# A change to a kernel

A Trainium2 kernel in raw Bass. Each change is traced through the code before it is run; then its result is given, and at the end why.

## The inputs

From the reference program:

~~~python
kernel_name = 'mk_flamingo_gated_d2_seqx_r4_d2bd43'
~~~

The reference program's inputs, by name, type and shape:

~~~text
x: float32 [128, 128, 256]
ctx_1024: float32 [128, 128, 256]
mask_BxSxS2_ik1: int32 [128, 128, 128]
g_xattn: float32 [2]
g_ffn: float32 [2]
L0_ffn_kernel: bfloat16 [256, 256]
L0_ffn_input_scale: float32 [1]
L0_ffn_kernel_scale: float32 [1]
L0_ffn_bias: bfloat16 [256]
L1_xattn_Wq: float32 [256, 256]
L1_xattn_bq: float32 [256]
L1_xattn_Wk: float32 [256, 256]
L1_xattn_bk: float32 [256]
L1_xattn_Wv: float32 [256, 256]
L1_xattn_bv: float32 [256]
L1_xattn_Wo: float32 [256, 256]
L1_xattn_bo: float32 [256]
L1_ffn_weight: float32 [256, 256]
L1_ffn_gamma: float32 [256]
L1_ffn_beta: float32 [256]
~~~

## The kernel

This version passes the check below. Parts that the changes do not touch are left out, as marked.

~~~python
from contextlib import ExitStack
import concourse.bass as bass
from concourse import mybir
FP32 = mybir.dt.float32
BF16 = mybir.dt.bfloat16
I32 = mybir.dt.int32
U32 = mybir.dt.uint32
ALU = mybir.AluOpType
ACT = mybir.ActivationFunctionType
AX = mybir.AxisListType
P = 128
D = 256
H = 16
DH = D // H
G = 4
HG = H // G
DC = D // P
VW = DH + 1
RING = 4
UNROLL = 2 * RING
EPS = 1e-5
SCALE = float(DH) ** -0.5
MASKED = -float(2 ** 100)
ROUND = 1.5 * 2.0 ** 23
# ... lines 25 to 29 left out
EXPONENT = 0x7F800000
QMAX = 127.0
THRESHOLD = 0.7
def build(nc, x, ctx, mask, g_xattn, g_ffn, f8_kernel, in_scale, kernel_scale, f8_bias,
          wq, bq, wk, bk, wv, bv, wo, bo, w_tern, gamma, beta, out):
    NB = x.shape[0]
# ... lines 36 to 39 left out
    def rows(v):
        return v.rearrange("(a n) -> a n", a=1).partition_broadcast(P)
    stack = ExitStack()
    with stack:
        def sb(name, shape, dt):
            return stack.enter_context(nc.sbuf_tensor(name, shape, dt))
        def ps(name, shape, dt):
            return stack.enter_context(nc.psum_tensor(name, shape, dt))
        def sem(name):
            return stack.enter_context(nc.semaphore(name))
        X = sb("X", [P, NB * D], FP32)
# ... lines 51 to 66 left out
        eps_col = sb("eps_col", [P, 2], FP32)
        shift4 = sb("shift4", [P, NB], FP32)
        rstd4 = sb("rstd4", [P, NB], FP32)
        absmax = sb("absmax", [P, NB], FP32)
        U = [sb(f"U{n}", [P, 4, P], FP32)[:, :, :] for n in range(RING)]
        UM = [sb(f"UM{n}", [P, 4, 2, P], FP32)[:, :, :, :] for n in range(RING)]
# ... lines 73 to 80 left out
        V = [sb(f"V{n}", [P, H, VW], FP32) for n in range(RING)]
# ... lines 82 to 90 left out
        nmax = sb("nmax", [P, H], FP32)
        rden = sb("rden", [P, H], FP32)
        attn = sb("attn", [P, D], FP32)
        ff_xy = sb("ff_xy", [P, 2, D], BF16)
# ... lines 95 to 114 left out
        q_eo = [UM[n // 2][:, n % 2 * DC:(n % 2 + 1) * DC, :, :] for n in range(RING)]
        c_x = [a_probs[n // 2][:, n % 2 * HG:(n % 2 + 1) * HG, :].rearrange("p h t -> p (h t)") for n in range(RING)]
        c_f = [UM[n // 2][:, n % 2 * DC:(n % 2 + 1) * DC, :, :] for n in range(RING)]
        c_qT = [t[:, 0:DC, :].rearrange("p c t -> p (c t)").bitcast(BF16).rearrange("p (c b t) -> p c b t", c=DC, b=2)
                for t in U]
        gb_T = sb("gb_T", [P, 2, DC], FP32)
        max_pair = ps("bank_max", [P, 2, HG, P], FP32)
        exp_pair = ps("bank_exp", [P, 2, HG, P], FP32)
        bank_max = [max_pair[:, n, :, :] for n in range(2)]
        bank_exp = [exp_pair[:, n, :, :] for n in range(2)]
# ... lines 125 to 135 left out
        CONSTS = 19
# ... lines 137 to 160 left out
        a_in_out = sem("a_in_out")
        a_masked = sem("a_masked")
        a_v_made = sem("a_v_made")
        a_max_scores = sem("a_max_scores")
# ... lines 165 to 168 left out
        a_scores = sem("a_scores")
        a_probs_made = sem("a_probs_made")
        a_attn_made = sem("a_attn_made")
        a_attn_out = sem("a_attn_out")
        a_attn_back = sem("a_attn_back")
        a_attn_normed = sem("a_attn_normed")
        a_x_added = sem("a_x_added")
        a_fx_made = sem("a_fx_made")
# ... lines 177 to 180 left out
        a_fq_Td = sem("a_fq_Td")
        a_fq_out = sem("a_fq_out")
        a_fy_made = sem("a_fy_made")
        a_y_out = sem("a_y_out")
# ... lines 185 to 229 left out
        A_LO, A_HI = -7, NB + 9
        A_ALONE = NB - 1
        AB = A_ALONE + 7
        B_ALONE = A_HI - AB
        B_LO, B_HI = -7, NB + 8
        def step_of(run, i):
            run(i, i % UNROLL, lambda off: 0 <= i + off < NB)
        def both_passes(run_a, run_b, settle=lambda: None):
            for i in range(A_LO, A_ALONE):
# ... lines 239 to 246 left out
            for i in range(B_ALONE, B_HI):
                step_of(run_b, i)
                if i < 9 or i >= NB - 8:
                    settle()
        def steps_c(run, lo, hi):
            for i in range(lo, hi):
                run(i, i % RING, lambda off: 0 <= i + off < NB // 2)
        def xs(b):
            return X[:, b * D:(b + 1) * D]
        def xs2(b):
            return X[:, b * D:(b + 2) * D]
        x_view = X[:, :].rearrange("p (b n) -> p b n", n=D)
        def col(t, b):
            return t[:, b:b + 1]
        def x_landed(b):
            return x_in[b % UNROLL], 16 * (b // UNROLL + 1)
        def ctx_landed(b, again):
            return ctx_in[b % RING], 16 * (again * NB // RING + b // RING + 1)
        def ctx_T_landed(b):
            return ctx_T_out[b % RING], 16 * (b // RING + 1)
        def upto(n):
            return min(max(n, 0), NB)
        def a_stats_by(i):
            return 2 * upto(i + 6) + 2 * upto(i - 2)
        def b_stats_by(i):
            return 2 * upto(i - 4) + 2 * upto(i + 8)
        def mask_landed(b):
            return mask_in[b % 2], 16 * (b // 2 + 1)
        @block.sync
        def _(sp):
# ... lines 277 to 288 left out
            for n, w in enumerate((wq, wk, wv, wo, w_tern)):
                sp.dma_start(X[:, (NB - 10 + 2 * n) * D:(NB - 8 + 2 * n) * D].rearrange("p (c n) -> p c n", c=DC),
                             w.rearrange("(c p) n -> p c n", p=P)).then_inc(weights_in, 16)
            def step_a(i, k, live):
# ... lines 293 to 304 left out
            def step_b(i, k, live):
                if live(4):
                    if i < 0:
                        sp.wait_ge(a_v_made, NB + i + 1)
                        sp.wait_ge(*ctx_T_landed(NB + i))
                    else:
                        sp.wait_ge(b_v_proj, i + 1)
                    sp.dma_start(a_ctx[k % RING], out_d[:, i + 4, :]).then_inc(ctx_in[k % RING], 16)
                if live(3):
                    if live(1):
                        sp.wait_ge(b_mask_made, i + 2)
                    sp.dma_start(mask_i[(k + 1) % 2], mask_d[:, i + 3, :]).then_inc(mask_in[(k + 1) % 2], 16)
# ... lines 317 to 321 left out
            sp.wait_ge(pass_end, 5)
            for i in range(NB // 2):
                sp.wait_ge(c_x_done, i + 1)
                sp.dma_start(out_d[:, 2 * i:2 * i + 2, :], x_view[:, 2 * i:2 * i + 2, :]).then_inc(stored[i % RING], 16)
            for n in range(RING):
                sp.wait_ge(stored[n], 16 * (NB // 2 // RING))
        @block.gpsimd
        def _(pool):
            own = [0]
            def mine(ins):
                own[0] += 1
                ins.then_inc(pool_own, 1)
            def settle():
                pool.wait_ge(pool_own, own[0])
# ... lines 336 to 350 left out
            def top_of_shift(k2):
                top = a_nmax[:, k2, :].rearrange("p (i b) -> p i b", i=4)
                mine(nc.gpsimd.tensor_copy(sh_v[:, :, :, 0], top))
                settle()
                return nc.gpsimd.tensor_tensor(sh_v[:, :, :, 1], top, sh_v[:, :, :, 0], ALU.subtract)
            def step_a(i, k, live):
                odd = k % 2 == 1
                if odd and (live(3) or live(-5)):
                    s = k // 2 % 2
                    lo, hi = 0 if live(-5) else 2, 4 if live(3) else 2
                    pool.wait_ge(a_stats, a_stats_by(i - 1))
                    mine(nc.gpsimd.tensor_tensor(a_var[:, lo:hi], a_stat[:, s, lo:hi, 1],
# ... lines 363 to 371 left out
                if live(1):
# ... lines 373 to 376 left out
                    nc.gpsimd.tensor_scalar(UM[s][:, :, 1, :], U[s][:, :, :], heads_eo[:, 1:2], 0.0,
                                            ALU.mult, ALU.add).then_inc(a_masked, 1)
                if live(-3):
                    pool.wait_ge(a_attn_normed, i - 2)
                    nc.gpsimd.tensor_tensor(xs(i - 3), xs(i - 3), attn[:, :], ALU.add).then_inc(a_x_added, 1)
                if live(1):
                    nc.gpsimd.tensor_scalar(V[s][:, :, 0:DH], a_ctx[s].rearrange("p (h d) -> p h d", d=DH),
                                            gate[:, 0:1], 0.0, ALU.mult, ALU.add).then_inc(a_v_made, 1)
                if live(0):
# ... lines 386 to 390 left out
            def step_b(i, k, live):
                odd = k % 2 == 1
                s = k // 2 % 2
                if odd and (live(5) or live(-7)):
                    lo, hi = 0 if live(-7) else 2, 4 if live(5) else 2
                    pool.wait_ge(b_stats, b_stats_by(i - 1))
                    mine(nc.gpsimd.tensor_tensor(a_var[:, lo:hi], a_stat[:, s, lo:hi, 1],
                                                 eps_col[:, 0:1].broadcast_to([P, hi - lo]), ALU.add))
                    nc.gpsimd.tensor_tensor(a_shift[:, s, lo:hi], zero_col[:, 0:1].broadcast_to([P, hi - lo]),
                                            a_stat[:, s, lo:hi, 0], ALU.subtract).then_inc(b_stats_got, 1)
                    settle()
                    mine(nc.gpsimd.tensor_tensor(a_rstd[:, s, lo:hi], a_var[:, lo:hi],
                                                 eps_col[:, 1:2].broadcast_to([P, hi - lo]), ALU.pow))
                    settle()
                    if live(-7):
                        mine(nc.gpsimd.tensor_tensor(rstd4[:, i - 7:i - 5], a_rstd[:, s, 0:2],
                                                     zero_col[:, 0:1].broadcast_to([P, 2]), ALU.add))
                        nc.gpsimd.tensor_tensor(shift4[:, i - 7:i - 5], a_shift[:, s, 0:2], a_rstd[:, s, 0:2],
                                                ALU.mult).then_inc(b_n2_ready, 1)
                    if live(5):
                        nc.gpsimd.tensor_tensor(a_shift[:, s, 2:4], a_shift[:, s, 2:4], a_rstd[:, s, 2:4], ALU.mult)\
                          .then_inc(b_n1_made, 1)
                if live(1):
                    if odd:
                        pool.wait_ge(b_qk_made, i + 3)
                    mine(nc.gpsimd.tensor_scalar(k_eo[(k + 1) % 2][:, :, 0, :], kT[(k + 1) % UNROLL], heads_eo[:, 0:1],
                                                 0.0, ALU.mult, ALU.add))
                    nc.gpsimd.tensor_scalar(k_eo[(k + 1) % 2][:, :, 1, :], kT[(k + 1) % UNROLL], heads_eo[:, 1:2], 0.0,
                                            ALU.mult, ALU.add).then_inc(b_masked, 1)
                if live(0):
                    for e in range(2):
                        mine(nc.gpsimd.tensor_scalar(q_eo[k % RING][:, :, e, :], qT[k % RING], heads_eo[:, e:e + 1], 0.0,
                                                     ALU.mult, ALU.add))
                    mine(nc.gpsimd.tensor_tensor(xs(i), xs(i), bo_bc[:, :], ALU.add))
                if live(-7):
                    pool.wait_ge(b_n2_made, i - 6)
                    mine(nc.gpsimd.tensor_tensor(n2[k % 2], n2[k % 2], gamma_bc[:, :], ALU.mult))
                    settle()
                    nc.gpsimd.tensor_tensor(n2[k % 2], n2[k % 2], beta_bc[:, :], ALU.add).then_inc(b_n2_scaled, 1)
                if live(0):
                    pool.wait_ge(b_max_made, i + 1)
                    top_of_shift(k % 2).then_inc(b_shift_made, 1)
# ... lines 433 to 439 left out
        def _(act):
# ... lines 441 to 443 left out
                act.wait_ge(set_w_T, n + 1)
                nc.scalar.activation(wT[n][:, :, :].rearrange("p c n -> p (c n)"), bank_t[n % 2][:, :], ACT.Copy)\
                  .then_inc(set_w_out, 1)
            act.wait_ge(set_w_T, 5)
            nc.scalar.activation(tern[:, :, :].rearrange("p c n -> p (c n)"), bank_t[0][:, :], ACT.Copy)\
              .then_inc(tern_made, 1)
            def attn_copy():
                return nc.scalar.activation(attn_T[:, :, :].rearrange("p g t -> p (g t)"), bank_o[:, :], ACT.Copy)
            def exp_of(n):
                return nc.scalar.activation(a_probs[n], exp_pair[:, :, :, :].rearrange("p i h t -> p (i h) t"), ACT.Exp,
                                            scale=SCALE)
            def normed(dst, b, s, n):
                return nc.scalar.activation(dst, xs(b), ACT.Identity, bias=a_shift[:, s, n:n + 1],
                                            scale=a_rstd[:, s, n:n + 1])
            def step_a(i, k, live):
                odd = k % 2 == 1
                if odd and live(2):
                    normed(a_xn[1], i + 2, (k // 2 + 1) % 2, 3).then_inc(a_xn_made, 1)
                if not odd and live(-5):
                    normed(ff_xy[:, 1, :], i - 5, (k + 7) // 2 % 2, 1).then_inc(a_fx_made, 1)
                if live(-2):
                    act.wait_ge(a_scores, 2 * (i - 2) + 1)
                    exp_of(1).then_inc(a_probs_made, 1)
                if live(1):
                    if live(-3):
                        act.wait_ge(*ctx_T_landed(i - 3))
                    act.wait_ge(a_in_Td, i + 2)
                    nc.scalar.activation(U[(k + 1) % RING][:, :, :].rearrange("p c t -> p (c t)"), bank_t[0][:, :],
                                         ACT.Copy).then_inc(a_in_out, 1)
                if live(-1):
                    act.wait_ge(a_shift_Td, i)
                    nc.scalar.activation(sh_T[(k + 1) % 2], bank_tb[1][:, 0:4 * P], ACT.Copy).then_inc(a_shift_out, 1)
                if odd and live(-9):
                    if live(-13):
                        act.wait_ge(a_y_used, (i - 13) // 2 + 1)
                    act.wait_ge(a_fy_made, (i - 9) // 2 + 1)
                    nc.scalar.activation(a_y[(k + 7) // 2 % 2].rearrange("p b n -> p (b n)"), bank_m[:, :],
                                         ACT.Copy, scale=scales[:, 3:4]).then_inc(a_y_out, 1)
                if live(-2):
                    act.wait_ge(a_scores, 2 * (i - 2) + 2)
                    exp_of(0).then_inc(a_probs_made, 1)
                if odd and (live(3) or live(-5)):
                    act.wait_ge(a_norm, (i + 3) // 2 + 1)
                if odd and live(-5):
                    if live(-7):
                        act.wait_ge(a_ff_scaled, (i - 7) // 2 + 1)
                    normed(ff_xy[:, 0, :], i - 5, k // 2 % 2, 0)
                if not odd and live(2):
                    normed(a_xn[0], i + 2, (k // 2 + 1) % 2, 2).then_inc(a_xn_made, 1)
                if not odd and live(-8):
                    act.wait_ge(a_fq_Td, (i - 8) // 2 + 1)
                    nc.scalar.activation(ff_qT2[:, :, :].rearrange("p c t -> p (c t)"), bank_tb[1][:, 4 * P:8 * P],
                                         ACT.Copy, scale=F8_UP).then_inc(a_fq_out, 1)
                if live(-2):
                    act.wait_ge(a_attn_made, i - 1)
                    attn_copy().then_inc(a_attn_out, 1)
            def exp_seed(ring):
                return nc.scalar.activation(exp_pair[:, :, :, :].rearrange("p i h t -> p (i h) t"),
                                            mask_T[ring].rearrange("p (o t) -> p o t", o=1).broadcast_to([P, H // 2, P]),
                                            ACT.Copy)
            def step_b(i, k, live):
                odd = k % 2 == 1
                if live(5) and not live(4):
                    act.wait_ge(b_primed, 1)
                if live(-2):
                    act.wait_ge(b_scores, 2 * (i - 2) + 1)
                    exp_of(1).then_inc(b_probs_made, 1)
                if live(-1):
                    act.wait_ge(b_shift_Td, i)
                    nc.scalar.activation(sh_mask_T[(k + 1) % 2], bank_tb[1][:, 0:5 * P], ACT.Copy)\
                      .then_inc(b_shift_out, 1)
                if live(-2):
                    act.wait_ge(b_probs_made, 2 * (i - 2) + 1)
                    exp_seed(k % 2).then_inc(b_exp_seeded, 1)
                if not odd and live(4):
                    act.wait_ge(b_n1_made, (i + 4) // 2 + 1)
                    for n in range(2):
                        normed(a_xn[n], i + 4 + n, (k // 2 + 1) % 2, 2 + n).then_inc(b_xn_made, 1)
                if live(-7):
                    if odd:
                        act.wait_ge(b_n2_ready, (i - 7) // 2 + 1)
                    if live(-9):
                        act.wait_ge(b_n2_used, i - 8)
                    nc.scalar.activation(n2[k % 2], xs(i - 7), ACT.Identity, bias=col(shift4, i - 7),
                                         scale=col(rstd4, i - 7)).then_inc(b_n2_made, 1)
                if live(1):
                    act.wait_ge(b_v_proj, i + 2)
                    nc.scalar.activation(V[(k + 1) % RING][:, :, 0:DH],
                                         bank_m[:, 0:D].rearrange("p (h d) -> p h d", d=DH), ACT.Copy)\
                      .then_inc(b_v_out, 1)
                if live(-2):
                    act.wait_ge(b_scores, 2 * (i - 2) + 2)
                    exp_of(0).then_inc(b_probs_made, 1)
                if live(-3):
                    act.wait_ge(b_cn_Td, i - 2)
                    nc.scalar.activation(cn_nT.rearrange("p c t -> p (c t)"), bank_t[1][:, D:2 * D], ACT.Copy)\
                      .then_inc(b_cn_out, 1)
                if live(-1):
                    if live(-2):
                        act.wait_ge(b_probs_made, 2 * (i - 2) + 2)
                    else:
                        act.wait_ge(b_shift_out, i)
                    exp_seed((k + 1) % 2).then_inc(b_exp_seeded, 1)
                if live(4):
                    act.wait_ge(b_in_Td, i + 5)
                    nc.scalar.activation(xn_T[:, :, k % 2, :], bank_t[0][:, 0:D].rearrange("p (c t) -> p c t", c=DC),
                                         ACT.Copy).then_inc(b_in_out, 1)
                if live(-2):
                    act.wait_ge(b_attn_made, i - 1)
                    attn_copy().then_inc(b_attn_out, 1)
            both_passes(step_a, step_b)
            act.drain().then_inc(pass_end, 1)
            act.wait_ge(pass_end, 5)
            def step_c(i, k, live):
                if live(0):
                    act.wait_ge(c_Td, i + 1)
                    for c in range(DC):
                        last = nc.scalar.activation(c_f[k][:, c, :, :],
                                                    bank_x[k].rearrange("p (b c t) -> p c b t", b=2, c=DC)[:, c],
                                                    ACT.Identity, bias=gb_T[:, 1, c:c + 1], scale=gb_T[:, 0, c:c + 1])
                    last.then_inc(c_out, 1)
                if live(3):
                    nc.scalar.activation(c_x[(k + 3) % RING][:, 0:D], xs(2 * i + 6), ACT.Identity,
                                         bias=col(shift4, 2 * i + 6), scale=col(rstd4, 2 * i + 6))\
                      .then_inc(c_normed, 1)
            steps_c(step_c, -3, NB // 2)
        @block.vector
        def _(vec):
            own = [0]
            def mine(ins):
                own[0] += 1
                ins.then_inc(vec_own, 1)
                return own[0]
            def settle(n=None):
                vec.wait_ge(vec_own, own[0] if n is None else n)
            v = nc.vector
            a_stats_done, b_stats_done = [0], [0]
            def a_stat_of(ins):
                a_stats_done[0] += 1
                ins.then_inc(a_stats, 1)
                return a_stats_done[0]
            def edge():
                settle()
                vec.wait_ge(a_stats, a_stats_done[0])
                if b_stats_done[0]:
                    vec.wait_ge(b_stats, b_stats_done[0])
            def b_stat_of(ins):
                b_stats_done[0] += 1
                ins.then_inc(b_stats, 1)
                return b_stats_done[0]
# ... lines 594 to 597 left out
            v.tensor_copy(bv_cols, bv_T[:, :].rearrange("p (c o) -> p c o", o=1).broadcast_to([P, DC, P]))\
             .then_inc(bv_made, 1)
            mine(v.reciprocal(scales[:, 2:3], scales[:, 0:1]))
            mine(v.reciprocal(inv_sk[:, :], scales[:, 1:2]))
            mine(v.tensor_tensor(scales[:, 3:4], scales[:, 0:1], scales[:, 1:2], ALU.mult))
            settle()
            mine(v.tensor_scalar(scales[:, 3:4], scales[:, 3:4], 1.0 / (F8_UP * F8_DOWN), None, ALU.mult))
            vec.wait_ge(ident_made, 2)
            eo = identf[:, :].rearrange("p (a e d) -> p a e d", e=2, d=DH)
            for e in range(2):
                mine(v.tensor_reduce(heads_eo[:, e:e + 1], eo[:, :, e, :], axis=AX.XY, op=ALU.max))
            def round_f8(dst, t, e):
                mine(v.tensor_scalar(e.bitcast(U32), t.bitcast(U32), EXPONENT, None, ALU.bitwise_and))
                settle()
                mine(v.tensor_scalar(e, e, F8_LEAST, F8_ROUND, ALU.max, ALU.mult))
                settle()
                mine(v.tensor_tensor(t, t, e, ALU.add))
                settle()
                return v.tensor_tensor(dst, t, e, ALU.subtract)
            for c in range(DC):
# ... lines 618 to 624 left out
                settle()
                mine(v.reciprocal(ff_t[:, :], ff_e[:, :]))
                mine(v.tensor_scalar(attn[:, :], attn[:, :], F8_DOWN, None, ALU.mult))
                settle()
                mine(v.scalar_tensor_tensor(f8_w[:, c, :], ff_t[:, :], 0.0, attn[:, :], ALU.mult, ALU.add))
                settle()
            vec.wait_ge(weights_in, 16 * 5)
            wt = X[:, (NB - 2) * D:NB * D]
            absw = scratch2[:, 2 * D:4 * D]
            mine(v.scalar_tensor_tensor(absw, wt, -1.0, wt, ALU.mult, ALU.max))
# ... lines 635 to 653 left out
            settle()
            mine(v.reciprocal(nmax[:, 6:7], nmax[:, 5:6]))
            settle()
            mine(v.tensor_tensor(alpha[:, :], bank_m[:, 2:3], nmax[:, 6:7], ALU.mult))
            vec.wait_ge(gates_made, 1)
            vec.wait_ge(bv_out, 1)
            mine(v.tensor_tensor(bo_bc[:, :], max_pair[:, 0, 0:2, :].rearrange("p h t -> p (h t)"), bo_bc[:, :], ALU.add))
            settle()
            mine(v.tensor_scalar(bo_bc[:, :], bo_bc[:, :], gate[:, 1:2], None, ALU.mult))
            settle()
            v.tensor_tensor(alpha[:, :], alpha[:, :], gate[:, 3:4], ALU.mult).then_inc(setup_done, 1)
            bank_oh = bank_o[:, :].rearrange("p (h c) -> p h c", h=H)
            def attn_scaled():
                return v.tensor_tensor(attn[:, :].rearrange("p (h d) -> p h d", d=DH), bank_oh[:, :, 0:DH],
                                       rden[:, :].rearrange("p (h o) -> p h o", o=1).broadcast_to([P, H, DH]),
                                       ALU.mult)
            def max_of(n, k2):
                return v.tensor_reduce(a_nmax[:, k2, n * H // 2:(n + 1) * H // 2],
                                       max_pair[:, :, :, :].rearrange("p i h t -> p (i h) t"), axis=AX.X,
                                       op=ALU.max, negate=True)
            def step_a(i, k, live):
                odd = k % 2 == 1
                s, n = (k + 1) // 2 % 2, (k + 1) % 2
                y = a_y[(k + 6) // 2 % 2]
                if live(0):
                    vec.wait_ge(a_max_scores, 2 * i + 1)
                    max_of(0, k % 2).then_inc(a_max_made, 1)
                if live(-3):
                    vec.wait_ge(a_attn_back, i - 2)
                    n_rden = mine(v.reciprocal(rden[:, :], bank_oh[:, :, DH]))
                if live(5):
                    vec.wait_ge(*x_landed(i + 5))
                    n_bn = a_stat_of(v.bn_stats(st6[:, :], xs(i + 5)))
                if live(-3):
                    settle(n_rden)
                    attn_scaled().then_inc(a_attn_normed, 1)
                if odd and (live(5) or live(-3)) and (live(1) or live(-7)) and not live(0):
                    vec.wait_ge(a_stats_got, (i + 1) // 2 + 1)
                if live(5):
                    vec.wait_ge(a_stats, n_bn)
                    a_stat_of(v.bn_aggr(a_stat[:, s, 2 + n, :], st6[:, :]))
                if odd and live(-7):
                    vec.wait_ge(a_fx_made, (i - 7) // 2 + 1)
                    v.tensor_scalar(a_t, ff_xy[:, :, :].rearrange("p b n -> p (b n)"), scales[:, 2:3],
                                    None, ALU.mult).then_inc(a_ff_scaled, 1)
                if not odd and live(-8):
                    if live(-10) and not live(0):
                        vec.wait_ge(a_fq_Td, (i - 10) // 2 + 1)
                    vec.wait_ge(a_grid_added, (i - 8) // 2 + 1)
                    v.tensor_tensor(ff_qq[:, :, :].rearrange("p b n -> p (b n)"), a_t, a_e, ALU.subtract)\
                     .then_inc(a_fq_made, 1)
                if live(0):
                    vec.wait_ge(a_max_scores, 2 * i + 2)
                    max_of(1, k % 2).then_inc(a_max_made, 1)
                if odd and live(-7):
                    vec.wait_ge(a_ff_scaled, (i - 7) // 2 + 1)
                    n_e = mine(v.tensor_scalar(a_e.bitcast(U32), a_t.bitcast(U32), EXPONENT, None, ALU.bitwise_and))
                if not odd and live(-10):
                    vec.wait_ge(a_y_out, (i - 10) // 2 + 1)
                    n_y = mine(v.tensor_tensor(y, y, f8_bias_bc[:, :].rearrange("p (b n) -> p b n", b=1)
                                               .broadcast_to([P, 2, D]), ALU.add))
                if live(-3):
                    vec.wait_ge(a_x_added, i - 2)
                    n_bn = a_stat_of(v.bn_stats(st6f[:, :], xs(i - 3)))
                if odd and live(-7):
                    settle(n_e)
                    v.tensor_scalar(a_e, a_e, F8_LEAST, F8_ROUND, ALU.max, ALU.mult).then_inc(a_grid_made, 1)
                if not odd and live(-10):
                    settle(n_y)
                    v.scalar_tensor_tensor(xs2(i - 10), y.rearrange("p b n -> p (b n)"), gate[:, 2:3],
                                           xs2(i - 10), ALU.mult, ALU.add).then_inc(a_y_used, 1)
                if live(-3):
                    vec.wait_ge(a_stats, n_bn)
                    a_stat_of(v.bn_aggr(a_stat[:, s, n, :], st6f[:, :]))
            def max_seed(ring):
                return v.tensor_copy(max_pair[:, :, :, :].rearrange("p i h t -> p (i h) t"),
                                     mask_b[ring].rearrange("p (o t) -> p o t", o=1).broadcast_to([P, H // 2, P]))
            def step_b(i, k, live):
                odd = k % 2 == 1
                s, n = (k + 1) // 2 % 2, (k + 1) % 2
                if live(5) and not live(4):
                    vec.wait_ge(b_primed, 1)
                if live(-4):
                    vec.wait_ge(b_y_made, i - 3)
                    v.scalar_tensor_tensor(xs(i - 4), bank_m[:, D:2 * D], gate[:, 1:2], xs(i - 4),
                                           ALU.mult, ALU.add).then_inc(b_y_added, 1)
                if live(-5):
                    vec.wait_ge(b_y_added, i - 4)
                    n_f = b_stat_of(v.bn_stats(st6_b[n][:, 6:12], xs(i - 5)))
                if live(7):
                    n_bn = b_stat_of(v.bn_stats(st6_b[n][:, 0:6], xs(i + 7)))
                if live(0):
                    vec.wait_ge(b_max_scores, 2 * i + 1)
                    n_max = mine(max_of(0, k % 2))
                    settle(n_max)
                    max_seed(k % RING).then_inc(b_max_seeded, 1)
                if live(-3):
                    vec.wait_ge(b_attn_back, i - 2)
                    mine(v.reciprocal(rden[:, :], bank_oh[:, :, DH]))
                    settle()
                    attn_scaled().then_inc(b_attn_normed, 1)
                if live(1):
                    vec.wait_ge(*mask_landed(i + 1))
                    v.tensor_scalar(mask_b[(k + 1) % RING], mask_i[(k + 1) % 2], 0.0, MASKED,
                                    ALU.is_equal, ALU.mult).then_inc(b_mask_made, 1)
                def biased(pair, part):
                    return v.tensor_tensor(pair.rearrange("p c b t -> p c (b t)"),
                                           bank_t[0][:, :].rearrange("p (c n) -> p c n", c=DC),
                                           bqk_T[:, part * DC:(part + 1) * DC].rearrange("p (c o) -> p c o", o=1)
                                           .broadcast_to([P, DC, 2 * P]), ALU.add)
                if odd and live(1) or not odd and live(2):
                    vec.wait_ge(b_qk_proj, i + 3)
                    (biased(k_pair[(k + 1) // 2 % RING], 1) if odd else biased(q_pair[(k + 2) // 2 % 2], 0))\
                        .then_inc(b_qk_made, 1)
                if odd and (live(7) or live(-5)) and (live(3) or live(-9)) and not live(0):
                    vec.wait_ge(b_stats_got, (i + 3) // 2 + 1)
                if live(-5):
                    vec.wait_ge(b_stats, n_f)
                    b_stat_of(v.bn_aggr(a_stat[:, s, n, :], st6_b[n][:, 6:12]))
                if live(7):
                    vec.wait_ge(b_stats, n_bn)
                    b_stat_of(v.bn_aggr(a_stat[:, s, 2 + n, :], st6_b[n][:, 0:6]))
                if live(-8):
                    vec.wait_ge(b_n2_scaled, i - 7)
                    v.tensor_reduce(col(absmax, i - 8), n2[(k + 1) % 2], axis=AX.X, op=ALU.max,
                                    apply_absolute_value=True).then_inc(b_n2_used, 1)
                if live(0):
                    vec.wait_ge(b_max_scores, 2 * i + 2)
                    max_of(1, k % 2).then_inc(b_max_made, 1)
                if live(1):
                    vec.wait_ge(b_mask_made, i + 2)
                    if live(0):
                        vec.wait_ge(b_max_made, i + 1)
                    max_seed((k + 1) % RING).then_inc(b_max_seeded, 1)
            both_passes(step_a, step_b, edge)
            vec.wait_ge(b_n2_used, NB)
            v.tensor_reduce(nmax[:, 0:1], absmax[:, :], axis=AX.X, op=ALU.max).then_inc(scale_in, 1)
            vec.wait_ge(scale_all, 1)
            mine(v.tensor_scalar(nmax[:, 2:3], nmax[:, 1:2], 1e-8, 1.0 / QMAX, ALU.max, ALU.mult))
            settle()
            mine(v.reciprocal(nmax[:, 3:4], nmax[:, 2:3]))
            mine(v.tensor_tensor(nmax[:, 4:5], nmax[:, 2:3], alpha[:, :], ALU.mult))
            settle()
# ... lines 797 to 802 left out
            def step_c(i, k, live):
                if live(0):
                    vec.wait_ge(c_out, i + 1)
                    v.tensor_scalar(c_qT[k].rearrange("p c b t -> p (c b t)"), c_f[k].rearrange("p c b t -> p (c b t)"),
                                    ROUND, ROUND, ALU.add, ALU.subtract).then_inc(c_q_made, 1)
                if live(-1):
                    vec.wait_ge(c_y_made, i)
                    v.scalar_tensor_tensor(xs2(2 * i - 2), bank_y[(k + 3) % RING],
                                           nmax[:, 4:5], xs2(2 * i - 2), ALU.mult, ALU.add).then_inc(c_x_done, 1)
                if live(3):
                    v.tensor_scalar(c_x[(k + 3) % RING][:, D:2 * D], xs(2 * i + 7), col(rstd4, 2 * i + 7),
                                    col(shift4, 2 * i + 7), ALU.mult, ALU.add).then_inc(c_normed_v, 1)
            steps_c(step_c, -3, NB // 2 + 1)
        @block.tensor
        def _(pe):
# ... lines 818 to 820 left out
            def weight_T(n):
                w = X[:, (NB - 10 + 2 * n) * D:(NB - 8 + 2 * n) * D]
                for ic in range(DC):
                    for oc in range(DC):
                        last = nc.tensor.transpose(
                            bank_t[n % 2][:, (ic * DC + oc) * P:(ic * DC + oc + 1) * P],
                            w[:, oc * D + ic * P:oc * D + (ic + 1) * P], identf[:, :])
                last.then_inc(set_w_T, 1)
            for n in range(4):
                if n >= 2:
                    pe.wait_ge(set_w_out, n - 1)
                weight_T(n)
            pe.wait_ge(tern_sum, 1)
            mm(bank_m[:, 0:1], ones, nmax[:, 0:1], start=True, stop=True).then_inc(tern_tot, 1)
            pe.wait_ge(tern_sum, 2)
            mm(bank_m[:, 1:3], ones, nmax[:, 3:5], start=True, stop=True).then_inc(tern_tot, 1)
            pe.wait_ge(set_w_out, 4)
            weight_T(4)
            pe.wait_ge(bv_made, 1)
            for c in range(DC):
                last = mm(max_pair[:, 0, 0:2, :].rearrange("p h t -> p (h t)"), bv_cols[:, c, :], woT[:, c, :],
                          start=c == 0, stop=c == DC - 1)
            last.then_inc(bv_out, 1)
            pe.wait_ge(setup_done, 1)
            def attn_transposes():
                for g in range(G):
                    last = nc.tensor.transpose(bank_o[:, g * P:(g + 1) * P], attn_T[:, g, :], identf[:, :])
                return last
            def add_shift(n, ring, start):
                for r in (2 * (1 - n), 2 * (1 - n) + 1):
                    last = mm(exp_pair[:, r % 2, :, :], ones_b[32 * r:32 * r + 32, :],
                              sh_T[ring][32 * r:32 * r + 32, :], start=start, stop=False, skip_group_check=True)
                return last
            def max_mm(r, c, now, start):
                return mm(max_pair[:, r % 2, 2 * c:2 * c + 2, :], now[0][32 * r:32 * r + 32, c, :],
                          now[1][32 * r:32 * r + 32, c, :, :], start=start, stop=True, skip_group_check=True)
            def exp_mm(r, c, before):
                return mm(exp_pair[:, r % 2, 2 * c:2 * c + 2, :], before[0][32 * r:32 * r + 32, c, :],
                          before[1][32 * r:32 * r + 32, c, :, :], start=False, stop=True, skip_group_check=True)
            def weigh(k4, n, c, j):
                r, e = 2 * n + j // 2, j % 2
                return mm(bank_o[32 * j:32 * j + VW, (2 * c + n) * P:(2 * c + n + 1) * P],
                          V[k4][:, 8 * c + 2 * r + e, :], a_probs[n][:, r % 2 * HG + 2 * c + e, :],
                          start=True, stop=True)
            def fill_a(i, n, k, live):
                now = (U[k % RING][:, 0:DC], UM[k % RING][:, DC:2 * DC])
                before = (U[(k + 2) % RING][:, DC:2 * DC], UM[(k + 2) % RING][:, 0:DC])
                lo, hi = 2 * n, 2 * (1 - n)
                if live(-2):
                    if n == 1:
                        pe.wait_ge(a_probs_made, 2 * (i - 2) + 1)
                    elif live(0):
                        pe.wait_ge(a_masked, i + 1)
                    add_shift(n, k % 2, True)
                elif live(0):
                    pe.wait_ge(a_masked, i + 1)
                for c in range(DC):
                    if live(0):
                        if c == 0 and n + 2 * i > 0:
                            pe.wait_ge(a_max_made, 2 * i + n)
                        max_mm(lo, c, now, True)
                        last = max_mm(lo + 1, c, now, True)
                        if c == DC - 1:
                            last.then_inc(a_max_scores, 1)
                    if live(-2):
                        exp_mm(hi, c, before)
                        last = exp_mm(hi + 1, c, before)
                        if c == DC - 1:
                            last.then_inc(a_scores, 1)
            def step_a(i, k, live):
                odd = k % 2 == 1
                fill_a(i, 0, k, live)
                if live(-3):
                    pe.wait_ge(a_attn_out, i - 2)
                    attn_transposes().then_inc(a_attn_back, 1)
                if live(1):
                    s = (k + 1) % RING
                    pe.wait_ge(a_xn_made, i + 2)
                    for n in range(DC):
                        nc.tensor.transpose(bank_t[0][:, n * P:(n + 1) * P], a_xn[(k + 1) % 2][:, n * P:(n + 1) * P],
                                            identf[:, :])
                    pe.wait_ge(*ctx_landed(i + 1, 0))
                    for n in range(DC):
                        last = nc.tensor.transpose(bank_t[0][:, (DC + n) * P:(DC + n + 1) * P],
                                                   a_ctx[s][:, n * P:(n + 1) * P], identf[:, :])
                    last.then_inc(a_in_Td, 1)
                if live(-1):
                    pe.wait_ge(a_shift_made, i)
                    for b in range(4):
                        last = nc.tensor.transpose(bank_tb[1][:, b * P:(b + 1) * P], sh[:, b * P:(b + 1) * P],
                                                   ident[:, :])
                    last.then_inc(a_shift_Td, 1)
                if odd and live(-9):
                    pe.wait_ge(a_fq_out, (i - 9) // 2 + 1)
                    for b in range(2):
                        for c in range(DC):
                            last = mm(bank_m[:, b * D:(b + 1) * D], ff_qT2[:, DC * b + c, :], f8_w[:, c, :],
                                      start=c == 0, stop=c == DC - 1)
                    last.then_inc(a_fy_made, 1)
                fill_a(i, 1, k, live)
                if live(-2):
                    if live(-3):
                        pe.wait_ge(a_attn_normed, i - 2)
                    if not live(0):
                        pe.wait_ge(a_v_made, i - 1)
                if live(-1) and not live(-2):
                    pe.wait_ge(a_shift_out, i)
                if live(-2):
                    for c in range(DC):
                        for j in range(HG):
                            if live(-1) and c == 0 and j == 1:
                                pe.wait_ge(a_shift_out, i)
                            weigh((k + 2) % RING, 1, c, j)
                if not odd and live(-8):
                    pe.wait_ge(a_fq_made, (i - 8) // 2 + 1)
                    for n in range(2 * DC):
                        last = nc.tensor.transpose(bank_tb[1][:, (4 + n) * P:(5 + n) * P],
                                                   ff_qq[:, n // DC, n % DC * P:(n % DC + 1) * P], ident[:, :])
                    last.then_inc(a_fq_Td, 1)
                if live(-2):
                    pe.wait_ge(a_probs_made, 2 * (i - 2) + 2)
                    for c in range(DC):
                        for j in range(HG):
                            last = weigh((k + 2) % RING, 0, c, j)
                    last.then_inc(a_attn_made, 1)
            def fill_b(i, n, k, live):
                now = (qT[k % RING], k_eo[k % 2])
                before = (kT[(k + 6) % UNROLL], q_eo[(k + 2) % RING])
                lo, hi = 2 * n, 2 * (1 - n)
                for c in range(DC):
                    if live(0):
                        if c == 0:
                            pe.wait_ge(b_max_seeded, 2 * i + n + 1)
                        max_mm(lo, c, now, False)
                        last = max_mm(lo + 1, c, now, False)
                        if c == DC - 1:
                            last.then_inc(b_max_scores, 1)
                    if live(-2):
                        if c == 0:
                            pe.wait_ge(b_exp_seeded, 2 * (i - 2) + n + 1)
                        exp_mm(hi, c, before)
                        exp_mm(hi + 1, c, before)
                if live(-2):
                    add_shift(n, k % 2, False).then_inc(b_scores, 1)
            def step_b(i, k, live):
                odd = k % 2 == 1
                if live(5) and not live(4):
                    for b in bank_max + bank_exp:
                        last = mm(b, ident[:, :], ident[:, :].rearrange("p (o t) -> p o t", o=1)
                                  .broadcast_to([P, HG, P]), start=True, stop=True, skip_group_check=True)
                    last.then_inc(b_primed, 1)
                if live(0) and not live(-3):
                    pe.wait_ge(b_masked, i + 1)
                fill_b(i, 0, k, live)
                if live(-3):
                    pe.wait_ge(b_attn_out, i - 2)
                    attn_transposes().then_inc(b_attn_back, 1)
                if live(-1):
                    pe.wait_ge(b_shift_made, i)
                    for b in range(4):
                        if odd and live(1) and b >= 2:
                            pe.wait_ge(*ctx_landed(i + b - 1, 1))
                        nc.tensor.transpose(bank_tb[1][:, b * P:(b + 1) * P], sh[:, b * P:(b + 1) * P], ident[:, :])
                    nc.tensor.transpose(bank_tb[1][:, 4 * P:5 * P], mask_b[(k + 3) % RING], ident[:, :])\
                      .then_inc(b_shift_Td, 1)
                elif odd and live(1):
                    for b in range(2, 4):
                        pe.wait_ge(*ctx_landed(i + b - 1, 1))
                if live(3):
                    pe.wait_ge(b_in_out, i + 4)
                def project_pair(w, src):
                    for n in range(DC):
                        for c in range(DC):
                            last = mm(bank_t[0][:, n * D:(n + 1) * D].rearrange("p (b t) -> p b t", b=2),
                                      w[:, c, n * P:(n + 1) * P], src(c), start=c == 0, stop=c == DC - 1)
                    last.then_inc(b_qk_proj, 1)
                if odd and live(1):
                    project_pair(wkT, lambda c: ctx_pair[(k + 1) // 2 % 2][:, :, c, :])
                elif not odd and live(2):
                    project_pair(wqT, lambda c: xn_T[:, c, :, :])
                if live(-4):
                    pe.wait_ge(b_y_added, i - 3)
                if live(1) and not live(-2) and (k + AB) % 2 == 1:
                    pe.wait_ge(a_y_out, (i + AB - 9) // 2 + 1)
                if live(1):
# ... lines 1006 to 1009 left out
                fill_b(i, 1, k, live)
                if live(-1) and not live(-2):
                    pe.wait_ge(b_shift_out, i)
                if live(-2):
                    if live(-3):
                        pe.wait_ge(b_attn_normed, i - 2)
                    for c in range(DC):
                        for j in range(HG):
                            if live(-1) and c == 0 and j == 1:
                                pe.wait_ge(b_shift_out, i)
                            if live(4) and c == 0 and j == 2:
                                pe.wait_ge(b_xn_made, i + 5)
                            weigh((k + 2) % RING, 1, c, j)
                if live(-3):
                    if not live(-2):
                        pe.wait_ge(b_attn_normed, i - 2)
                    for c in range(DC):
                        last = nc.tensor.transpose(bank_t[1][:, D + c * P:D + (c + 1) * P], attn[:, c * P:(c + 1) * P],
                                                   identf[:, :])
                    last.then_inc(b_cn_Td, 1)
                if odd and live(1) or not odd and live(2):
                    pe.wait_ge(b_qk_made, i + 3)
                if live(4):
                    if not live(-2):
                        pe.wait_ge(b_xn_made, i + 5)
                    for c in range(DC):
# ... lines 1036 to 1038 left out
                if live(-2):
                    for c in range(DC):
                        for j in range(HG):
                            if c == 0 and j == 0:
                                pe.wait_ge(b_probs_made, 2 * (i - 2) + 2)
                            if live(1) and c == 0 and j == 1:
                                pe.wait_ge(b_v_out, i + 2)
                            if live(1) and c == 0 and j == 2:
                                pe.wait_ge(b_masked, i + 2)
                            last = weigh((k + 2) % RING, 0, c, j)
                    last.then_inc(b_attn_made, 1)
                elif live(1):
                    pe.wait_ge(b_v_out, i + 2)
                if live(-3):
# ... lines 1053 to 1059 left out
            def step_c(i, k, live):
# ... lines 1061 to 1069 left out
                if live(0):
# ... lines 1071 to 1075 left out
                    last.then_inc(c_y_made, 1)
            steps_c(step_c, -2, NB // 2)
INPUTS = ['x', 'ctx_1024', 'mask_BxSxS2_ik1', 'g_xattn', 'g_ffn', 'L0_ffn_kernel', 'L0_ffn_input_scale',
          'L0_ffn_kernel_scale', 'L0_ffn_bias', 'L1_xattn_Wq', 'L1_xattn_bq', 'L1_xattn_Wk', 'L1_xattn_bk',
          'L1_xattn_Wv', 'L1_xattn_bv', 'L1_xattn_Wo', 'L1_xattn_bo', 'L1_ffn_weight', 'L1_ffn_gamma',
          'L1_ffn_beta']
def kernel(**inputs):
# ... lines 1083 to 1087 left out
    for name in INPUTS:
        a = np.ascontiguousarray(inputs[name])
        arrays[f"in_{name}"] = a
        args.append(nc.dram_tensor(f"in_{name}", a.shape, mybir.dt.from_np(a.dtype), kind="ExternalInput").ap())
    shape = arrays["in_x"].shape
    args.append(nc.dram_tensor("out_y", shape, FP32, kind="ExternalOutput").ap())
# ... lines 1094 to 1097 left out
~~~

## The check

Each version is built for the chip and then run in the instruction-level simulator with its race detector on. The run must end, and the outputs must be finite and agree with the reference within bounds. A version can fail by a data race, a semaphore race, a deadlock, NaN or inf, wrong values, a read of memory that it has not written, or a refusal by the build. The simulator fills memory that was never written with NaN and refuses most reads of bytes that still belong to an earlier tile.

## Change 1, to the kernel above

~~~diff
--- before.py
+++ after.py
@@ -464,6 +464,9 @@
                 if live(-2):
                     act.wait_ge(a_scores, 2 * (i - 2) + 1)
                     exp_of(1).then_inc(a_probs_made, 1)
+                if live(-3):
+                    act.wait_ge(a_attn_made, i - 2)
+                    attn_copy().then_inc(a_attn_out, 1)
                 if live(1):
                     if live(-3):
                         act.wait_ge(*ctx_T_landed(i - 3))
@@ -494,9 +497,6 @@
                     act.wait_ge(a_fq_Td, (i - 8) // 2 + 1)
                     nc.scalar.activation(ff_qT2[:, :, :].rearrange("p c t -> p (c t)"), bank_tb[1][:, 4 * P:8 * P],
                                          ACT.Copy, scale=F8_UP).then_inc(a_fq_out, 1)
-                if live(-2):
-                    act.wait_ge(a_attn_made, i - 1)
-                    attn_copy().then_inc(a_attn_out, 1)
             def exp_seed(ring):
                 return nc.scalar.activation(exp_pair[:, :, :, :].rearrange("p i h t -> p (i h) t"),
                                             mask_T[ring].rearrange("p (o t) -> p o t", o=1).broadcast_to([P, H // 2, P]),
@@ -678,15 +678,9 @@
                 if live(0):
                     vec.wait_ge(a_max_scores, 2 * i + 1)
                     max_of(0, k % 2).then_inc(a_max_made, 1)
-                if live(-3):
-                    vec.wait_ge(a_attn_back, i - 2)
-                    n_rden = mine(v.reciprocal(rden[:, :], bank_oh[:, :, DH]))
                 if live(5):
                     vec.wait_ge(*x_landed(i + 5))
                     n_bn = a_stat_of(v.bn_stats(st6[:, :], xs(i + 5)))
-                if live(-3):
-                    settle(n_rden)
-                    attn_scaled().then_inc(a_attn_normed, 1)
                 if odd and (live(5) or live(-3)) and (live(1) or live(-7)) and not live(0):
                     vec.wait_ge(a_stats_got, (i + 1) // 2 + 1)
                 if live(5):
@@ -702,6 +696,11 @@
                     vec.wait_ge(a_grid_added, (i - 8) // 2 + 1)
                     v.tensor_tensor(ff_qq[:, :, :].rearrange("p b n -> p (b n)"), a_t, a_e, ALU.subtract)\
                      .then_inc(a_fq_made, 1)
+                if live(-3):
+                    vec.wait_ge(a_attn_back, i - 2)
+                    mine(v.reciprocal(rden[:, :], bank_oh[:, :, DH]))
+                    settle()
+                    attn_scaled().then_inc(a_attn_normed, 1)
                 if live(0):
                     vec.wait_ge(a_max_scores, 2 * i + 2)
                     max_of(1, k % 2).then_inc(a_max_made, 1)
@@ -891,8 +890,11 @@
                 odd = k % 2 == 1
                 fill_a(i, 0, k, live)
                 if live(-3):
-                    pe.wait_ge(a_attn_out, i - 2)
-                    attn_transposes().then_inc(a_attn_back, 1)
+                    pe.wait_ge(a_probs_made, 2 * (i - 3) + 2)
+                    for c in range(DC):
+                        for j in range(HG):
+                            last = weigh((k + 1) % RING, 0, c, j)
+                    last.then_inc(a_attn_made, 1)
                 if live(1):
                     s = (k + 1) % RING
                     pe.wait_ge(a_xn_made, i + 2)
@@ -917,6 +919,9 @@
                             last = mm(bank_m[:, b * D:(b + 1) * D], ff_qT2[:, DC * b + c, :], f8_w[:, c, :],
                                       start=c == 0, stop=c == DC - 1)
                     last.then_inc(a_fy_made, 1)
+                if live(-3):
+                    pe.wait_ge(a_attn_out, i - 2)
+                    attn_transposes().then_inc(a_attn_back, 1)
                 fill_a(i, 1, k, live)
                 if live(-2):
                     if live(-3):
@@ -937,12 +942,6 @@
                         last = nc.tensor.transpose(bank_tb[1][:, (4 + n) * P:(5 + n) * P],
                                                    ff_qq[:, n // DC, n % DC * P:(n % DC + 1) * P], ident[:, :])
                     last.then_inc(a_fq_Td, 1)
-                if live(-2):
-                    pe.wait_ge(a_probs_made, 2 * (i - 2) + 2)
-                    for c in range(DC):
-                        for j in range(HG):
-                            last = weigh((k + 2) % RING, 0, c, j)
-                    last.then_inc(a_attn_made, 1)
             def fill_b(i, n, k, live):
                 now = (qT[k % RING], k_eo[k % 2])
                 before = (kT[(k + 6) % UNROLL], q_eo[(k + 2) % RING])
~~~

### Trace

1. The hunks, in the diff's order.
 - ACT `step_a`: adds `attn_copy` under `live(-3)`, with a wait on `a_attn_made` >= i-2, after `exp_of(1)`. It reads bank_o and writes attn_T.
 - ACT `step_a`: removes the `live(-2)` copy at the end, with its wait i-1.
 - DVE `step_a`: removes the early reciprocal and `attn_scaled`. It adds them after the ff_qq subtract, with the wait on `a_attn_back` >= i-2 and a settle.
 - PE `step_a`: in the slot after `fill_a(i, 0)`, the transposes are replaced by the n=0 weigh of block i-3. It uses V slot k+1 and a_probs[0], waits on `a_probs_made` >= 2(i-3)+2 and increments `a_attn_made`.
 - PE: the transposes, with the wait on `a_attn_out`, move to just before `fill_a(i, 1)`.
 - PE: the end-of-step n=0 weigh is removed, and its wait `a_probs_made` >= 2(i-2)+2 goes with it.

2. Counts. `a_attn_made` is incremented once per live(-3) step. At i=3 PE raises it to 1, and ACT waits for i-2 = 1. At i=10 the value is 8 on both sides. At i=NB+2 it reaches NB. `a_attn_out` and `a_attn_back` also reach i-2 in step i. Both passes still count one per block, and A_HI = NB+9 includes step NB+2.

3. Deadlock? In step 3, PE runs `fill_a(3,0)`, which releases ACT's `exp_of(1)` for block 1. PE's weigh waits for `a_probs_made` >= 2, supplied by ACT in step 2. ACT's copy needs `a_attn_made` >= 1, which PE gives before it waits for anything ACT does later in step 3. PE's transposes need `a_attn_out` >= 1, given next, and DVE then gets `a_attn_back` >= 1. `fill_a(3,1)` waits for `a_max_made` >= 7, from `max_of(0)` at the top of DVE's step. The printed lines close no cycle.

4. V reuse. The weigh in step i reads `V[(k + 1) % RING]`, block i-3. In the same step GpSimd writes `V[s]` for block i+1, which is the same slot. Can it overwrite early? Before it, under live(-3), stands `pool.wait_ge(a_attn_normed, i - 2)`. That value comes only after attn_scaled of block i-3, hence after the transposes, the copy and the weigh. That wait closes it: at i=3, `a_attn_normed` >= 1 precedes the write of block 4 into slot 0.

5. a_probs[0]. `exp_of(0)` of step i overwrites it after `a_scores` >= 2(i-2)+2, which `fill_a(i,1)` raises. The weigh of block i-3 is issued earlier on PE. The Trainium skill's page on TensorE states that matmuls start and complete in program order, so the increment implies that the weigh has read its operand. Closed.

6. bank_o. The n=1 weigh of block i-2 is followed in step i+1 by the n=0 weigh on the other column blocks, then copy, transposes and scaling. The next n=1 weigh waits for `a_attn_normed` >= i-2. attn_T is rewritten after `a_attn_made`, which follows the previous transposes on PE. Both are ordered.

7. The removed wait. Which other access relied on `pe.wait_ge(a_probs_made, 2 * (i - 2) + 2)` at the end of the step? `exp_of(0)` reads all of `exp_pair[:, :, :, :]`. The next PE writer of exp_pair is `add_shift(0, k % 2, True)` in `fill_a` of the following step. With n=0, r is 2 and 3, so r % 2 is 0 and 1: both banks are written with start=True. In `fill_a`, the `a_probs_made` wait exists only for n == 1; for n == 0 the code has just `elif live(0): pe.wait_ge(a_masked, i + 1)`.

8. By hand at step 3.
 - PE in step 2 runs `fill_a(2,1)` and raises `a_scores` to 2.
 - ACT in step 2 then passes `a_scores` >= 2 and starts `exp_of(0)` of block 0, reading both banks; its completion takes `a_probs_made` to 2.
 - PE in step 2 meanwhile passes `a_shift_out` >= 2 and issues the n=1 weighs of block 0, which need only a_probs[1].
 - Step 2 now has no further wait in step_a, because live(-8) is false.
 - PE in step 3 waits for `a_masked` >= 4, then writes exp_pair with add_shift for block 1.
 - The wait for `a_probs_made` >= 2 comes only after the whole of `fill_a(3,0)`.

9. Does another chain put the read first? `a_shift_out` is raised by an ACT copy that stands before `exp_of(0)` in the ACT step. `a_masked` >= 4 comes from GpSimd's step 2; its guarding lines before the printed half are left out. The U it reads is filled by ACT's step-2 `a_in_out`, also before `exp_of(0)`. `a_xn_made` for the even step's a_xn[0] does follow `exp_of(0)` on ACT, but PE waits for it only after `fill_a(3,0)`. `a_max_made` >= 6 comes after add_shift and comes from DVE, whose printed step-2 waits reach nothing later than that exp. None of these orders the read.

10. A middle trip, i=10. `exp_of(0)` of block 7 reads in ACT step 9. PE step 9 ends with n=1 weighs gated by `a_attn_normed` >= 7 and `a_shift_out` >= 9. Neither follows that exp. For an even predecessor, say step 10 before 11, `a_fq_made` >= 2 comes from DVE after `a_grid_added`, with no printed link to it either. At i=NB, live(0) is false, so even the a_masked wait is absent for n == 0.

11. Handover. At a-step NB+1, b-step -5 (AB = NB+6) primes bank_exp if the left-out lines of both_passes pair them by AB. The last `exp_of(0)` would then have its wait in a-step NB+2, after the priming. This rests partly on unseen lines and only repeats the finding.

12. Effect. TensorE may write banks that ScalarE is reading. The Trainium skill's PSUM page calls for semaphore guards per bank and quadrant and says that such overlap raises a collision and corrupts reads. The first unordered pair appears at step 3, early in pass A. Overwritten scores could also change values, but the missing order exists whatever the timing, so it ranks first. The forecast is a data race on exp_pair between ScalarE's `exp_of(0)` and TensorE's next `add_shift`. The remaining uncertainty is a link in left-out lines, mainly GpSimd's waits before `a_masked`.

Verdict before the run: it fails with a data race (chance of passing: 7 in 100).

### Result

The version failed with a data race.

~~~text
PsumBankConflict: PSUM bank conflict (core 0): PE WRITE(bank_exp) and the earlier PE WRITE(bank_exp) both use PSUM bank 2, partitions 0-31, and nothing orders them: the earlier instruction is PE instruction #83 and engine PE is only synchronized with PE instructions through #74. PSUM collision: two Tensor Engine matmuls from different row tiles (stationary operands at SBUF partitions 0 and 64, tiling mode 32x128) write the same PSUM bank quadrant (partitions 0-127 and 0-127) without ordering. The PE array runs different row tiles of one tiling mode concurrently; on trn2 this is NRT error 1004 (PSUM_COLLISION) at 4 or more fp32 columns per matmul and silently wrong sums at 1-2 columns.
Prior Instruction I-17976 :  PE Matmult out=[dt.float32@bank_exp_set+256:[[1024, 128], [1, 256]]] in=[dt.float32@UM0_set+256:[[1024, 32], [1, 256]], dt.float32@U0_set+384:[[512, 32], [1, 128]]] start_tensor_calc=False stop_tensor_calc=True tile_size=(32, 128) tile_position=(0, 0) 
Current Instruction I-17988 :  PE Matmult wait:S[a_masked]>=4 out=[dt.float32@bank_exp_set:[[1024, 128], [1, 512]]] in=[dt.bfloat16@sh_T1_set+40960:[[640, 32], [1, 512]], dt.bfloat16@ones_b_set+8192:[[128, 32], [1, 128]]] start_tensor_calc=True stop_tensor_calc=False tile_size=(32, 128) tile_position=(64, 0) 
~~~

## Trying a fix

Steps 7 and 8 found the dropped wait. The message pairs its step-3 `add_shift` (row 64, `a_masked` >= 4) with step 2's `exp_mm` (row 0, bank 2), not with `exp_of(0)`. Waiting for `a_probs_made` before that writer orders both; step 11's priming needs it too.

~~~diff
--- before.py
+++ after.py
@@ -869,6 +869,9 @@
                     if n == 1:
                         pe.wait_ge(a_probs_made, 2 * (i - 2) + 1)
-                    elif live(0):
-                        pe.wait_ge(a_masked, i + 1)
+                    else:
+                        if live(-3):
+                            pe.wait_ge(a_probs_made, 2 * (i - 3) + 2)
+                        if live(0):
+                            pe.wait_ge(a_masked, i + 1)
                     add_shift(n, k % 2, True)
                 elif live(0):
@@ -908,4 +911,6 @@
                     last.then_inc(a_in_Td, 1)
                 if live(-1):
+                    if odd and live(-9):
+                        pe.wait_ge(a_fq_out, (i - 9) // 2 + 1)
                     pe.wait_ge(a_shift_made, i)
                     for b in range(4):
@@ -965,4 +970,5 @@
                 odd = k % 2 == 1
                 if live(5) and not live(4):
+                    pe.wait_ge(a_probs_made, 2 * NB)
                     for b in bank_max + bank_exp:
                         last = mm(b, ident[:, :], ident[:, :].rearrange("p (o t) -> p o t", o=1)
~~~

Step 3 now waits for count 2, which follows block 0's scores; priming waits for 2 * NB. Moving `a_attn_out` also left the shift transposes unordered with ACT's preceding `ff_qT2` read of `bank_tb[1]`, so `a_fq_out` is awaited there. ACT supplies each count in an earlier step, or before its own `b_primed` wait, so no cycle appears. The pass pairing and GpSimd's left-out waits remain the risk. Chance of passing: 86 in 100.

The patched version passed the check.

The pass confirms that with all three waits in place no race is reported; the patched version was not run on a chip. The `fill_a` wait cures the reported fault and keeps the moved weigh, copy and transposes. The first `max_mm` calls also stand behind `exp_of(0)`, as they did before change 1. The `a_fq_out` and `2 * NB` hunks were not tested alone, and both rest partly on left-out lines.

## Why change 1 failed

The deciding rule is in the message and on the Trainium skill's PSUM page: matmuls from different row tiles of one tiling mode may not write one bank and quadrant at once. Queue order does not separate them. Before the change, the wait for `a_probs_made` at the end of the step did, because ACT gives that count only after `a_scores`, hence after the last `exp_mm`. If the two overlap on a chip, it raises error 1004, since each writes at least 256 columns.

The trace in hindsight. Steps 7 and 8 decided it: they found the removed wait, the unguarded `add_shift` and the exact moment, step 3 of pass A.

Step 12 names another pair for the report: "between ScalarE's `exp_of(0)` and TensorE's next `add_shift`". The message names two PE writes, and no step considered row tiles. The ScalarE pair lacks the same order on the printed lines, but the message does not report it.

The result settles step 9's doubt for the PE pair: `a_masked` >= 4 did not order it. Step 11 rested on the left-out `both_passes` lines. The patched version guards the handover with `2 * NB`, but no run shows a fault there. No step asked what else the moved `a_attn_out` wait had ordered, such as ACT's `ff_qT2` read of `bank_tb[1]`.

To carry over. When a PE wait on another engine's completion is removed or moved past matmuls, check what it ordered besides that engine's own access, in particular earlier matmuls from another row tile that write the same PSUM bank and quadrant.
